# Splitting the x loads into head pairs, a second host layout of x for the residual add, and deeper tile pools

A Trainium2 kernel in Tile, reviewed for correctness before it was run.

## The reference

~~~python
import numpy as np
import jax
import jax.numpy as jnp
def _softmax(x, axis=-1):
    return jax.nn.softmax(x, axis=axis)
def _gelu(x):
    return jax.nn.gelu(x, approximate=True)
def _silu(x):
    return jax.nn.silu(x)
def _sigmoid(x):
    return jax.nn.sigmoid(x)
def _layernorm(x, axis=-1, eps=1e-05):
    m = jnp.mean(x, axis=axis, keepdims=True)
    v = jnp.var(x, axis=axis, keepdims=True)
    return (x - m) / jnp.sqrt(v + eps)
def _scatter_add(tgt, idx, src, axis=0):
    return tgt.at[idx].add(src)
def _segment_sum(src, seg, n):
    return jax.ops.segment_sum(src, seg, n)
kernel_name = 'mk_adaln_ffn_d1_seqx_r4_9f8172'
def setup_inputs(seed: int=0):
    np.random.seed(seed)
    _w = jnp.asarray
    def _rec_inputs():
        import jax
        import jax.numpy as jnp
        _rk = jax.random.key(seed)
        x = -0.0003929 + 0.9999 * jax.random.normal(jax.random.fold_in(_rk, 1), (64, 64, 1024), jnp.float32)
        _lenS = 64 - jax.random.randint(jax.random.fold_in(_rk, 7), (64,), 0, max(1, 64 // 4) + 1, jnp.int32)
        _lenS2 = 64 - jax.random.randint(jax.random.fold_in(_rk, 8), (64,), 0, max(1, 64 // 4) + 1, jnp.int32)
        itok_B_8_3872 = jax.random.randint(jax.random.fold_in(_rk, 11), (64,), 8, 3873, jnp.int32)
        return (x, itok_B_8_3872)
    x, itok_B_8_3872 = _rec_inputs()
    def _L0_cond_setup():
        import math
        import jax, jax.numpy as jnp
        import numpy as np
        H, N, B, L = (64, 64, 16, 1024)
        DT_MIN, DT_MAX = (0.001, 0.1)
        def _get_kernel(log_dt, C, log_A_real, A_imag, length):
            Cc = C[..., 0] + 1j * C[..., 1]
            dt = jnp.exp(log_dt)
            A = -jnp.exp(log_A_real) + 1j * A_imag
            dtA = A * dt[:, None]
            P = dtA[:, :, None] * jnp.arange(length, dtype=jnp.float32)
            Cs = Cc * (jnp.exp(dtA) - 1.0) / A
            K = 2.0 * jnp.einsum('hn,hnl->hl', Cs, jnp.exp(P)).real
            return K
        key = jax.random.key(seed)
        ks = jax.random.split(key, 6)
        u = jax.random.normal(ks[0], (B, H, L), dtype=jnp.float32)
        length = jax.random.randint(ks[1], (B,), 0, L)
        log_dt = jax.random.uniform(ks[2], (H,), dtype=jnp.float32) * (math.log(DT_MAX) - math.log(DT_MIN)) + math.log(DT_MIN)
        C = jax.random.normal(ks[3], (H, N, 2), dtype=jnp.float32)
        log_A_real = jnp.log(0.5 * jnp.ones((H, N), dtype=jnp.float32))
        A_imag = math.pi * jnp.broadcast_to(jnp.arange(N, dtype=jnp.float32), (H, N))
        D = jax.random.normal(ks[4], (H,), dtype=jnp.float32)
        return {'u': u, 'length': length, 'log_dt': log_dt, 'C': C, 'log_A_real': log_A_real, 'A_imag': A_imag, 'D': D}
    _L0_cond_all = _L0_cond_setup()
    _L0_cond_in = {k: v for k, v in _L0_cond_all.items() if k in ('log_dt', 'C', 'log_A_real', 'A_imag', 'D')}
    del _L0_cond_all
    def _L0_ffn_setup():
        import jax, jax.numpy as jnp
        import numpy as np
        BATCH, SEQ, D = (2, 512, 1024)
        K, TOPK, RANK = (64, 16, 16)
        ALPHA = 32.0
        SCALING = ALPHA / RANK
        key = jax.random.key(seed)
        k1, k2, k3, k4 = jax.random.split(key, 4)
        x = jax.random.normal(k1, (BATCH, SEQ, D), dtype=jnp.float32)
        A = jax.random.normal(k2, (K, RANK, D), dtype=jnp.float32) * 0.02
        B = jax.random.normal(k3, (K, D, RANK), dtype=jnp.float32) * 0.02
        Wr = jax.random.normal(k4, (K, D), dtype=jnp.float32) * 0.02
        return {'x': x, 'A': A, 'B': B, 'Wr': Wr}
    _L0_ffn_all = _L0_ffn_setup()
    _L0_ffn_in = {k: v for k, v in _L0_ffn_all.items() if k in ('A', 'B', 'Wr')}
    del _L0_ffn_all
    return {'x': x, 'itok_B_8_3872': itok_B_8_3872, 'L0_cond_log_dt': _L0_cond_in['log_dt'], 'L0_cond_C': _L0_cond_in['C'], 'L0_cond_log_A_real': _L0_cond_in['log_A_real'], 'L0_cond_A_imag': _L0_cond_in['A_imag'], 'L0_cond_D': _L0_cond_in['D'], 'L0_ffn_A': _L0_ffn_in['A'], 'L0_ffn_B': _L0_ffn_in['B'], 'L0_ffn_Wr': _L0_ffn_in['Wr']}
def reference(x, itok_B_8_3872, L0_cond_log_dt, L0_cond_C, L0_cond_log_A_real, L0_cond_A_imag, L0_cond_D, L0_ffn_A, L0_ffn_B, L0_ffn_Wr):
    import jax
    import jax.numpy as jnp
    def _L0_cond_ref(u, length, log_dt, C, log_A_real, A_imag, D):
        import math
        import jax, jax.numpy as jnp
        import numpy as np
        H, N, B, L = (64, 64, 16, 1024)
        DT_MIN, DT_MAX = (0.001, 0.1)
        def _get_kernel(log_dt, C, log_A_real, A_imag, length):
            Cc = C[..., 0] + 1j * C[..., 1]
            dt = jnp.exp(log_dt)
            A = -jnp.exp(log_A_real) + 1j * A_imag
            dtA = A * dt[:, None]
            P = dtA[:, :, None] * jnp.arange(length, dtype=jnp.float32)
            Cs = Cc * (jnp.exp(dtA) - 1.0) / A
            K = 2.0 * jnp.einsum('hn,hnl->hl', Cs, jnp.exp(P)).real
            return K
        Bq, Hq, Lq = u.shape
        mask = (jnp.arange(Lq) < length[:, None]).astype(u.dtype)
        u_m = u * mask[:, None, :]
        kernel = _get_kernel(log_dt, C, log_A_real, A_imag, Lq)
        n = 2 * Lq
        k_f = jnp.fft.rfft(kernel, n=n)
        u_f = jnp.fft.rfft(u_m, n=n)
        y = jnp.fft.irfft(u_f * k_f, n=n)[..., :Lq]
        y = y + u_m * D[:, None]
        return y * mask[:, None, :]
    def _L0_ffn_ref(x, A, B, Wr):
        import jax, jax.numpy as jnp
        import numpy as np
        BATCH, SEQ, D = (2, 512, 1024)
        K, TOPK, RANK = (64, 16, 16)
        ALPHA = 32.0
        SCALING = ALPHA / RANK
        prefix = x.shape[:-1]
        xf = x.reshape(-1, x.shape[-1])
        N = xf.shape[0]
        scores = xf @ Wr.T
        top_vals, top_idx = jax.lax.top_k(scores, TOPK)
        gates = jax.nn.softmax(top_vals, axis=-1)
        G = jnp.zeros((N, K), xf.dtype).at[jnp.arange(N)[:, None], top_idx].set(gates)
        h = jnp.einsum('nd,krd->nkr', xf, A)
        out = jnp.einsum('nkr,kdr->nd', h * G[:, :, None], B)
        return (out * SCALING).reshape(*prefix, -1)
    x = x + _L0_ffn_ref(_L0_cond_ref(x, itok_B_8_3872, L0_cond_log_dt, L0_cond_C, L0_cond_log_A_real, L0_cond_A_imag, L0_cond_D), L0_ffn_A, L0_ffn_B, L0_ffn_Wr)
    return x
_drawn_inputs = setup_inputs
def setup_inputs(seed=0):
    import zlib
    import numpy as np
    out = dict(_drawn_inputs(seed))
    spreads = {'L0_cond_log_A_real': (-0.6931471824645996, 0.2)}
    factors = {}
    for name, (base, spread) in spreads.items():
        noise = np.random.default_rng([zlib.crc32(name.encode()), seed]).standard_normal(out[name].shape)
        drawn = base * np.exp(spread * noise) if base else spread * noise
        out[name] = jnp.asarray(drawn.astype(out[name].dtype))
    for name, factor in factors.items():
        out[name] = (out[name] * factor).astype(out[name].dtype)
    return out
~~~

## The kernel before

This version passed the check below.

~~~python
import math
from contextlib import ExitStack
import numpy as np
import concourse.bacc as bacc
import concourse.bass as bass
import concourse.tile as tile
from concourse import mybir
from concourse.bass_utils import run_bass_kernel_spmd
from concourse.masks import make_identity
F32 = mybir.dt.float32
I32 = mybir.dt.int32
AF = mybir.ActivationFunctionType
ALU = mybir.AluOpType
AX = mybir.AxisListType
PSUM = bass.MemoryType.PSUM
P = 128
NB = 64
NH = 64
L = 1024
NBLK = L // P
NS = 64
NE = 64
RANK = 16
KC = NE * RANK // P
SCALING = 2.0
HG = 8
NG = NH // HG
TOK = HG * NB
NTT = TOK // P
LB = 64
LA = L // LB
NL = LB + 2 * LA
KROW = P - 1 + L
INV2PI = 1.0 / (2.0 * math.pi)
MAGIC = 12582912.0
C1 = 6.28125
C2 = round((2.0 * math.pi - C1) * 2.0**20) / 2.0**20
C3 = float(np.float32(2.0 * math.pi - C1 - C2))
PI_IN = 3.1415925
LOG2E = 1.4426950408889634
LN2_HI = 0.693359375
LN2_LO = float(np.float32(math.log(2.0) - 0.693359375))
SPLIT = 65.0
LOWEST = -3.0e38
def constants():
    c = np.zeros((P, 3 * NL + 1 + NBLK), np.float32)
    lv = np.concatenate([np.arange(LB), LB * np.arange(LA), LB * np.arange(LA)])
    first = np.concatenate([np.ones(LB + LA), np.zeros(LA)])
    cos = np.stack([first, np.concatenate([np.zeros(LB + LA), np.ones(LA)])])
    cos = np.repeat(cos, NS, axis=0)
    c[:, :NL] = lv
    c[:, NL : 2 * NL] = 0.25 * cos
    c[:, 2 * NL : 3 * NL] = (0.5 * math.pi) * cos
    c[:NS, 3 * NL] = 1.0
    c[NS:, 3 * NL] = -1.0
    c[:, 3 * NL + 1 :] = P * np.arange(NBLK)[None, :] + np.arange(P)[:, None]
    return c
def body(ctx: ExitStack, tc, x, lens, par, dvec, at, bm, wt, cst, out):
    nc = tc.nc
    V = nc.vector
    const = ctx.enter_context(tc.tile_pool(name="const", bufs=1))
    dram = ctx.enter_context(tc.tile_pool(name="dram", bufs=1, space=bass.MemoryType.DRAM))
    xp = ctx.enter_context(tc.tile_pool(name="xp", bufs=3))
    yp = ctx.enter_context(tc.tile_pool(name="yp", bufs=2))
    tp = ctx.enter_context(tc.tile_pool(name="tp", bufs=3))
    tabp = ctx.enter_context(tc.tile_pool(name="tabp", bufs=1))
    ps_c = ctx.enter_context(tc.tile_pool(name="ps_c", bufs=2, space=PSUM))
    ps_m = ctx.enter_context(tc.tile_pool(name="ps_m", bufs=3, space=PSUM))
    ps_k = ctx.enter_context(tc.tile_pool(name="ps_k", bufs=1, space=PSUM))
    ps_s = ctx.enter_context(tc.tile_pool(name="ps_s", bufs=1, space=PSUM))
    ps_g = ctx.enter_context(tc.tile_pool(name="ps_g", bufs=1, space=PSUM))
    par_sb = const.tile([P, 5, NH], F32, tag="par", name="par_sb")
    nc.sync.dma_start(par_sb, par)
    cst_sb = const.tile([P, 3 * NL + 1 + NBLK], F32, tag="cst", name="cst_sb")
    nc.scalar.dma_start(cst_sb, cst)
    d_sb = const.tile([1, NH], F32, tag="dvec", name="d_sb")
    nc.scalar.dma_start(d_sb, dvec)
    lens_sb = const.tile([P, NB], I32, tag="lens", name="lens_sb")
    nc.scalar.dma_start(lens_sb, lens.partition_broadcast(P))
    lv, qv, bv = (cst_sb[:, i * NL : (i + 1) * NL] for i in range(3))
    sgn = cst_sb[:, 3 * NL : 3 * NL + 1]
    feat = cst_sb[:, 3 * NL + 1 :]
    ident = const.tile([P, P], F32, tag="ident", name="ident")
    make_identity(nc, ident)
    krows = dram.tile([NH, KROW], F32, tag="krows", name="krows")
    zero = const.tile([NH, P - 1], F32, tag="zero", name="zero")
    nc.gpsimd.memset(zero, 0.0)
    nc.scalar.dma_start(krows[:, : P - 1], zero)
    x_tiles = {}
    def load_x(g):
        t = xp.tile([P, HG, NBLK * NB], F32, tag="x", name=f"x_{g}")
        for i in range(0, HG, 2):
            h = g * HG + i
            nc.sync.dma_start(t[:, i : i + 2, :], x[h : h + 2].rearrange("h p c -> p h c"))
        x_tiles[g] = t
    load_x(0)
    prep_ctx = ExitStack()
    prep = prep_ctx.enter_context(tc.tile_pool(name="prep", bufs=1))
    def new(name, w=NH, dtype=F32, keep=False):
        pool = const if keep else prep
        return pool.tile([P, w], dtype, tag=f"p_{name}", name=f"p_{name}")
    def tt(o, a, b, o_):
        V.tensor_tensor(out=o, in0=a, in1=b, op=o_)
        return o
    def ts(o, a, s1, o1, s2=None, o2=None):
        if o2 is None:
            V.tensor_scalar(out=o, in0=a, scalar1=s1, scalar2=None, op0=o1)
        else:
            V.tensor_scalar(out=o, in0=a, scalar1=s1, scalar2=s2, op0=o1, op1=o2)
        return o
    def stt(o, a, s, o1, b, o2):
        V.scalar_tensor_tensor(out=o, in0=a, scalar=s, in1=b, op0=o1, op1=o2)
        return o
    def exp_parts(xin, name, w):
        xc = ts(new(name + "x", w), xin, -87.0, ALU.max, 88.0, ALU.min)
        k = ts(new(name + "k", w), xc, LOG2E, ALU.mult)
        ts(k, k, MAGIC, ALU.add, MAGIC, ALU.subtract)
        stt(xc, k, -LN2_HI, ALU.mult, xc, ALU.add)
        stt(xc, k, -LN2_LO, ALU.mult, xc, ALU.add)
        q = ts(new(name + "q", w), xc, 1.0 / math.factorial(8), ALU.mult)
        for i in range(7, 0, -1):
            stt(q, q, 1.0 / math.factorial(i), ALU.add, xc, ALU.mult)
        s = new(name + "s", w, I32)
        ts(s, k, 127.0, ALU.add, 8388608.0, ALU.mult)
        return s.bitcast(F32), q
    def reduced(o, k, xh, xl, q, b):
        if q is None:
            ts(k, xh, INV2PI, ALU.mult)
        else:
            stt(k, xh, INV2PI, ALU.mult, q, ALU.add)
        yield
        ts(k, k, MAGIC, ALU.add, MAGIC, ALU.subtract)
        yield
        stt(o, k, -C1, ALU.mult, xh, ALU.add)
        yield
        stt(o, k, -C2, ALU.mult, o, ALU.add)
        yield
        if xl is not None:
            tt(o, o, xl, ALU.add)
            yield
        if b is not None:
            tt(o, o, b, ALU.add)
            yield
        stt(o, k, -C3, ALU.mult, o, ALU.add)
        yield
        ts(o, o, PI_IN, ALU.min, -PI_IN, ALU.max)
        yield
    log_both = par_sb[:, 0:2, :].rearrange("p a h -> p (a h)")
    a_im, c_re, c_im = (par_sb[:, i, :] for i in (2, 3, 4))
    s, q = exp_parts(log_both, "e", 2 * NH)
    both = new("both", 2 * NH)
    tt(both, s, q, ALU.mult)
    tt(both, both, s, ALU.add)
    dt = both[:, :NH]
    a_re = ts(new("are"), both[:, NH:], -1.0, ALU.mult)
    dt_re = tt(new("dtre", keep=True), a_re, dt, ALU.mult)
    theta = tt(new("theta"), a_im, dt, ALU.mult)
    th_hi = new("thhi", keep=True)
    th_lo = new("thlo", keep=True)
    ts(th_hi, theta, SPLIT, ALU.mult)
    tt(th_lo, th_hi, theta, ALU.subtract)
    tt(th_hi, th_hi, th_lo, ALU.subtract)
    tt(th_lo, theta, th_hi, ALU.subtract)
    s, q = exp_parts(dt_re, "f", NH)
    em1 = tt(new("em1"), s, q, ALU.mult)
    stt(em1, s, -1.0, ALU.add, em1, ALU.add)
    r = new("r")
    for _ in reduced(r, new("rk"), theta, None, None, None):
        pass
    sin = new("sin")
    nc.scalar.activation(sin, r, AF.Sin)
    s2 = new("s2")
    nc.scalar.activation(s2, r, AF.Sin, scale=0.5)
    tt(s2, s2, s2, ALU.mult)
    ts(s2, s2, 2.0, ALU.mult)
    e_im = stt(new("eim"), em1, 1.0, ALU.add, sin, ALU.mult)
    e_re = ts(new("ere"), s2, -1.0, ALU.mult, 1.0, ALU.add)
    tt(e_re, e_re, em1, ALU.mult)
    tt(e_re, e_re, s2, ALU.subtract)
    den = tt(new("den"), a_re, a_re, ALU.mult)
    t1 = tt(new("t1"), a_im, a_im, ALU.mult)
    tt(den, den, t1, ALU.add)
    rden = new("rden")
    V.reciprocal(rden, den)
    n_re = tt(new("nre"), e_re, a_re, ALU.mult)
    tt(t1, e_im, a_im, ALU.mult)
    tt(n_re, n_re, t1, ALU.add)
    n_im = tt(new("nim"), e_im, a_re, ALU.mult)
    tt(t1, e_re, a_im, ALU.mult)
    tt(n_im, n_im, t1, ALU.subtract)
    tt(n_re, n_re, rden, ALU.mult)
    tt(n_im, n_im, rden, ALU.mult)
    alpha = tt(new("alpha", keep=True), c_re, n_re, ALU.mult)
    tt(t1, c_im, n_im, ALU.mult)
    tt(alpha, alpha, t1, ALU.subtract)
    ts(alpha, alpha, sgn, ALU.mult, 2.0, ALU.mult)
    beta = tt(new("beta", keep=True), c_re, n_im, ALU.mult)
    tt(t1, c_im, n_re, ALU.mult)
    tt(beta, beta, t1, ALU.add)
    ts(beta, beta, -2.0, ALU.mult)
    prep_ctx.close()
    gp = ctx.enter_context(tc.tile_pool(name="gp", bufs=1))
    gxp = ctx.enter_context(tc.tile_pool(name="gxp", bufs=KC))
    op = ctx.enter_context(tc.tile_pool(name="op", bufs=2))
    lens_f = const.tile([P, NB], F32, tag="lensf", name="lens_f")
    V.tensor_copy(lens_f, lens_sb)
    mask = const.tile([P, NBLK, NB], F32, tag="mask", name="mask")
    tt(mask, feat.unsqueeze(2).to_broadcast([P, NBLK, NB]),
       lens_f.unsqueeze(1).to_broadcast([P, NBLK, NB]), ALU.is_lt)
    at_sb = const.tile([P, NBLK, NE * RANK], F32, tag="at", name="at_sb")
    bm_sb = const.tile([P, KC, L], F32, tag="bm", name="bm_sb")
    wt_sb = const.tile([P, NBLK, NE], F32, tag="wt", name="wt_sb")
    def load_weights():
        nc.scalar.dma_start(wt_sb, wt)
        for i in range(0, NBLK, 2):
            nc.scalar.dma_start(at_sb[:, i : i + 2, :], at[:, i : i + 2, :])
        for i in range(0, KC, 2):
            nc.scalar.dma_start(bm_sb[:, i : i + 2, :], bm[:, i : i + 2, :])
    tabs = {}
    def tables(g):
        hs = slice(g * HG, (g + 1) * HG)
        wide = [P, HG, NL]
        def cols(c):
            return c.unsqueeze(1).to_broadcast(wide)
        def heads(c, n=NL):
            return c[:, hs].unsqueeze(2).to_broadcast([P, HG, n])
        xh = tabp.tile(wide, F32, tag="xh", name=f"xh_{g}")
        xl = tabp.tile(wide, F32, tag="xl", name=f"xl_{g}")
        k = tabp.tile(wide, F32, tag="k", name=f"k_{g}")
        tt(xh, heads(dt_re), cols(lv), ALU.mult)
        w = tabp.tile(wide, F32, tag="w", name=f"w_{g}")
        nc.scalar.activation(w, xh, AF.Exp)
        yield
        xh = tabp.tile(wide, F32, tag="xh", name=f"xh2_{g}")
        tt(xh, heads(th_hi), cols(lv), ALU.mult)
        yield
        tt(xl, heads(th_lo), cols(lv), ALU.mult)
        yield
        yield from reduced(xh, k, xh, xl, cols(qv), cols(bv))
        nc.scalar.activation(xh, xh, AF.Sin)
        tt(w, w, xh, ALU.mult)
        yield
        v = tabp.tile([P, HG, LA], F32, tag="v", name=f"v_{g}")
        v2 = tabp.tile([P, HG, LA], F32, tag="v2", name=f"v2_{g}")
        tt(v, w[:, :, LB : LB + LA], heads(alpha, LA), ALU.mult)
        yield
        tt(v2, w[:, :, LB + LA :], heads(beta, LA), ALU.mult)
        yield
        tt(v, v, v2, ALU.add)
        tabs[g] = (w, v)
    t_tiles = {}
    def conv_kernels(g):
        w, v = tabs.pop(g)
        pk = ps_k.tile([LA, HG, LB], F32, tag="pk", name=f"pk_{g}")
        for i in range(HG):
            nc.tensor.matmul(pk[:, i, :], lhsT=v[:, i, :], rhs=w[:, i, :LB], start=True, stop=True)
        ks = tabp.tile([LA, HG, LB], F32, tag="ks", name=f"ks_{g}")
        nc.scalar.copy(ks, pk)
        h0 = g * HG
        tt(ks[0:1, :, 0:1], ks[0:1, :, 0:1], d_sb[0:1, h0 : h0 + HG].unsqueeze(2), ALU.add)
        nc.sync.dma_start(
            krows[h0 : h0 + HG, P - 1 :].rearrange("h (a b) -> a h b", b=LB), ks
        )
    def load_toeplitz(h):
        t = tp.tile([P, L], F32, tag="toep", name=f"toep_{h}")
        row = krows[h : h + 1, :]
        nc.sync.dma_start(t, bass.AP(row.tensor, row.offset, [[1, P], [1, L]]))
        t_tiles[h] = t
    def conv(g, steps):
        y = yp.tile([P, NBLK, HG, NB], F32, tag="y", name=f"y_{g}")
        xt = x_tiles[g]
        for i in range(HG):
            load_toeplitz(g * HG + i)
            t = t_tiles.pop(g * HG + i)
            pc = ps_c.tile([P, NBLK, NB], F32, tag="pc", name=f"pc_{g}_{i}")
            flat = pc.rearrange("p k b -> p (k b)")
            for d in range(NBLK):
                nc.tensor.matmul(
                    flat[:, d * NB :],
                    lhsT=t[:, d * P : (d + 1) * P],
                    rhs=xt[:, i, : (NBLK - d) * NB],
                    start=(d == 0),
                    stop=(d == NBLK - 1),
                )
            tt(y[:, :, i, :], pc, mask, ALU.mult)
            for _ in range(3):
                next(steps, None)
        for _ in steps:
            pass
        return y
    def gates(g, y):
        pscore = ps_s.tile([P, NTT, NE], F32, tag="psc", name=f"psc_{g}")
        yf = y.rearrange("p k h b -> p k (h b)")
        for t in range(NTT):
            for d in range(NBLK):
                nc.tensor.matmul(
                    pscore[:, t, :],
                    lhsT=yf[:, d, t * P : (t + 1) * P],
                    rhs=wt_sb[:, d, :],
                    start=(d == 0),
                    stop=(d == NBLK - 1),
                )
        sc = gp.tile([P, NTT, NE], F32, tag="sc", name=f"sc_{g}")
        V.tensor_copy(sc, pscore)
        m1 = gp.tile([P, NTT, 8], F32, tag="m1", name=f"m1_{g}")
        m2 = gp.tile([P, NTT, 8], F32, tag="m2", name=f"m2_{g}")
        sa = gp.tile([P, NTT, NE], F32, tag="sa", name=f"sa_{g}")
        sb = gp.tile([P, NTT, NE], F32, tag="sb", name=f"sb_{g}")
        for t in range(NTT):
            V.max(out=m1[:, t, :], in_=sc[:, t, :])
        for t in range(NTT):
            V.match_replace(out=sa[:, t, :], in_to_replace=m1[:, t, :], in_values=sc[:, t, :], imm_value=LOWEST)
        for t in range(NTT):
            V.max(out=m2[:, t, :], in_=sa[:, t, :])
        for t in range(NTT):
            V.match_replace(out=sb[:, t, :], in_to_replace=m2[:, t, :], in_values=sa[:, t, :], imm_value=LOWEST)
        tt(sb, sb, sc, ALU.not_equal)
        tt(sa, sc, m1[:, :, 0:1].to_broadcast([P, NTT, NE]), ALU.subtract)
        ex = sa
        nc.scalar.activation(ex, sa, AF.Exp)
        tt(ex, ex, sb, ALU.mult)
        den = gp.tile([P, NTT], F32, tag="den", name=f"den_{g}")
        V.tensor_reduce(den, ex, AX.X, ALU.add)
        rd = gp.tile([P, NTT], F32, tag="rd", name=f"rd_{g}")
        V.reciprocal(rd, den)
        tt(ex, ex, rd.unsqueeze(2).to_broadcast([P, NTT, NE]), ALU.mult)
        pg = ps_g.tile([NE, TOK], F32, tag="pg", name=f"pg_{g}")
        for t in range(NTT):
            nc.tensor.transpose(pg[:, t * P : (t + 1) * P], ex[:, t, :], ident)
        gt = gp.tile([NE, TOK], F32, tag="gt", name=f"gt_{g}")
        nc.scalar.copy(gt, pg)
        return gt
    def spread_gates(g, gt):
        spread = []
        n = P // RANK
        for c in range(KC):
            gx = gxp.tile([P, TOK], F32, tag="gx", name=f"gx_{g}_{c}")
            nc.scalar.dma_start(
                gx, gt[c * n : (c + 1) * n, :].unsqueeze(1).to_broadcast([n, RANK, TOK])
            )
            spread.append(gx)
        return spread
    def ffn(g, y, spread):
        yf = y.rearrange("p k h b -> p k (h b)")
        for c in range(KC):
            ph = ps_m.tile([P, TOK], F32, tag="pm", name=f"ph_{g}_{c}")
            for d in range(NBLK):
                nc.tensor.matmul(
                    ph,
                    lhsT=at_sb[:, d, c * P : (c + 1) * P],
                    rhs=yf[:, d, :],
                    start=(d == 0),
                    stop=(d == NBLK - 1),
                )
            tt(spread[c], ph, spread[c], ALU.mult)
        xt = x_tiles.pop(g)
        for d in range(NBLK):
            po = ps_m.tile([P, HG, NB], F32, tag="pm", name=f"po_{g}_{d}")
            for c in range(KC):
                nc.tensor.matmul(
                    po.rearrange("p h b -> p (h b)"),
                    lhsT=bm_sb[:, c, d * P : (d + 1) * P],
                    rhs=spread[c],
                    start=(c == 0),
                    stop=(c == KC - 1),
                )
            o = op.tile([P, HG, NB], F32, tag="o", name=f"o_{g}_{d}")
            stt(o, po, SCALING, ALU.mult, xt[:, :, d * NB : (d + 1) * NB], ALU.add)
            nc.scalar.dma_start(out[g, d], o.rearrange("p h b -> p (h b)"))
    def conv_and_gates(g):
        steps = tables(g + 1) if g + 1 < NG else iter(())
        y = conv(g, steps)
        gt = gates(g, y)
        if g + 1 < NG:
            conv_kernels(g + 1)
            load_x(g + 1)
        return y, gt
    for _ in tables(0):
        pass
    conv_kernels(0)
    load_weights()
    y, gt = conv_and_gates(0)
    for g in range(NG):
        spread = spread_gates(g, gt)
        coming = conv_and_gates(g + 1) if g + 1 < NG else (None, None)
        ffn(g, y, spread)
        y, gt = coming
def kernel(x, itok_B_8_3872, L0_cond_log_dt, L0_cond_C, L0_cond_log_A_real, L0_cond_A_imag,
           L0_cond_D, L0_ffn_A, L0_ffn_B, L0_ffn_Wr):
    x, lens, log_dt, C, lar, aim, D, A, B, Wr = (
        np.asarray(v) for v in (x, itok_B_8_3872, L0_cond_log_dt, L0_cond_C, L0_cond_log_A_real,
                                L0_cond_A_imag, L0_cond_D, L0_ffn_A, L0_ffn_B, L0_ffn_Wr))
    xr = x.reshape(NB, NH, NBLK, P)[..., ::-1].transpose(1, 3, 2, 0)
    par = np.stack([np.broadcast_to(log_dt[None, :], (NS, NH)), lar.T, aim.T, C[..., 0].T, C[..., 1].T], axis=1)
    arrays = {
        "x": xr.reshape(NH, P, NBLK * NB),
        "lens": lens,
        "par": np.concatenate([par, par], axis=0),
        "dvec": D.reshape(1, NH),
        "at": A.reshape(NE * RANK, NBLK, P).transpose(2, 1, 0),
        "bm": B.transpose(0, 2, 1).reshape(KC, P, NBLK, P)[..., ::-1].reshape(KC, P, L).transpose(1, 0, 2),
        "wt": Wr.reshape(NE, NBLK, P).transpose(2, 1, 0),
        "cst": constants(),
    }
    arrays = {f"in_{k}": np.ascontiguousarray(v) for k, v in arrays.items()}
    nc = bacc.Bacc("TRN2", target_bir_lowering=False, num_devices=1)
    args = [
        nc.dram_tensor(k, v.shape, mybir.dt.from_np(v.dtype), kind="ExternalInput").ap()
        for k, v in arrays.items()
    ]
    args.append(nc.dram_tensor("out", (NG, NBLK, P, TOK), F32, kind="ExternalOutput").ap())
    with tile.TileContext(nc) as tc, ExitStack() as ctx:
        body(ctx, tc, *args)
    r = run_bass_kernel_spmd(nc, [arrays], core_ids=[0])
    got = r.results[0]["out"].reshape(NG, NBLK, P, HG, NB)[:, :, ::-1]
    return np.ascontiguousarray(got.transpose(4, 0, 3, 1, 2)).reshape(NB, NH, L)
~~~

## The change

The change stops keeping a whole group of x in SBUF from the convolution until the residual add. The convolution now loads x two heads at a time, and the residual arrives separately through a host-permuted copy `xo`, loaded straight into the output tile. The SBUF this frees goes to more buffers for Toeplitz tiles, spread gates and output tiles, so that loads run further ahead of the matmuls. The residual loads are issued from GpSimd, whose queue is nearly idle.

~~~diff
--- before.py
+++ after.py
@@ -54,16 +54,16 @@
     c[:NS, 3 * NL] = 1.0
     c[NS:, 3 * NL] = -1.0
     c[:, 3 * NL + 1 :] = P * np.arange(NBLK)[None, :] + np.arange(P)[:, None]
     return c
-def body(ctx: ExitStack, tc, x, lens, par, dvec, at, bm, wt, cst, out):
+def body(ctx: ExitStack, tc, x, xo, lens, par, dvec, at, bm, wt, cst, out):
     nc = tc.nc
     V = nc.vector
     const = ctx.enter_context(tc.tile_pool(name="const", bufs=1))
     dram = ctx.enter_context(tc.tile_pool(name="dram", bufs=1, space=bass.MemoryType.DRAM))
-    xp = ctx.enter_context(tc.tile_pool(name="xp", bufs=3))
+    xp = ctx.enter_context(tc.tile_pool(name="xp", bufs=5))
     yp = ctx.enter_context(tc.tile_pool(name="yp", bufs=2))
-    tp = ctx.enter_context(tc.tile_pool(name="tp", bufs=3))
+    tp = ctx.enter_context(tc.tile_pool(name="tp", bufs=6))
     tabp = ctx.enter_context(tc.tile_pool(name="tabp", bufs=1))
     ps_c = ctx.enter_context(tc.tile_pool(name="ps_c", bufs=2, space=PSUM))
     ps_m = ctx.enter_context(tc.tile_pool(name="ps_m", bufs=3, space=PSUM))
     ps_k = ctx.enter_context(tc.tile_pool(name="ps_k", bufs=1, space=PSUM))
@@ -86,15 +86,14 @@
     zero = const.tile([NH, P - 1], F32, tag="zero", name="zero")
     nc.gpsimd.memset(zero, 0.0)
     nc.scalar.dma_start(krows[:, : P - 1], zero)
     x_tiles = {}
-    def load_x(g):
-        t = xp.tile([P, HG, NBLK * NB], F32, tag="x", name=f"x_{g}")
-        for i in range(0, HG, 2):
-            h = g * HG + i
-            nc.sync.dma_start(t[:, i : i + 2, :], x[h : h + 2].rearrange("h p c -> p h c"))
-        x_tiles[g] = t
+    def load_x(h):
+        t = xp.tile([P, 2, NBLK * NB], F32, tag="x", name=f"x_{h}")
+        nc.sync.dma_start(t, x[h : h + 2].rearrange("h p c -> p h c"))
+        x_tiles[h] = t
     load_x(0)
+    load_x(2)
     prep_ctx = ExitStack()
     prep = prep_ctx.enter_context(tc.tile_pool(name="prep", bufs=1))
     def new(name, w=NH, dtype=F32, keep=False):
         pool = const if keep else prep
@@ -199,10 +198,10 @@
     tt(beta, beta, t1, ALU.add)
     ts(beta, beta, -2.0, ALU.mult)
     prep_ctx.close()
     gp = ctx.enter_context(tc.tile_pool(name="gp", bufs=1))
-    gxp = ctx.enter_context(tc.tile_pool(name="gxp", bufs=KC))
-    op = ctx.enter_context(tc.tile_pool(name="op", bufs=2))
+    gxp = ctx.enter_context(tc.tile_pool(name="gxp", bufs=KC + 4))
+    op = ctx.enter_context(tc.tile_pool(name="op", bufs=4))
     lens_f = const.tile([P, NB], F32, tag="lensf", name="lens_f")
     V.tensor_copy(lens_f, lens_sb)
     mask = const.tile([P, NBLK, NB], F32, tag="mask", name="mask")
     tt(mask, feat.unsqueeze(2).to_broadcast([P, NBLK, NB]),
@@ -267,19 +266,23 @@
         nc.sync.dma_start(t, bass.AP(row.tensor, row.offset, [[1, P], [1, L]]))
         t_tiles[h] = t
     def conv(g, steps):
         y = yp.tile([P, NBLK, HG, NB], F32, tag="y", name=f"y_{g}")
-        xt = x_tiles[g]
         for i in range(HG):
-            load_toeplitz(g * HG + i)
-            t = t_tiles.pop(g * HG + i)
+            h = g * HG + i
+            if i % 2 == 0:
+                if h not in x_tiles:
+                    load_x(h)
+                xt = x_tiles.pop(h)
+            load_toeplitz(h)
+            t = t_tiles.pop(h)
             pc = ps_c.tile([P, NBLK, NB], F32, tag="pc", name=f"pc_{g}_{i}")
             flat = pc.rearrange("p k b -> p (k b)")
             for d in range(NBLK):
                 nc.tensor.matmul(
                     flat[:, d * NB :],
                     lhsT=t[:, d * P : (d + 1) * P],
-                    rhs=xt[:, i, : (NBLK - d) * NB],
+                    rhs=xt[:, i % 2, : (NBLK - d) * NB],
                     start=(d == 0),
                     stop=(d == NBLK - 1),
                 )
             tt(y[:, :, i, :], pc, mask, ALU.mult)
@@ -352,10 +355,11 @@
                     start=(d == 0),
                     stop=(d == NBLK - 1),
                 )
             tt(spread[c], ph, spread[c], ALU.mult)
-        xt = x_tiles.pop(g)
         for d in range(NBLK):
+            o = op.tile([P, HG, NB], F32, tag="o", name=f"o_{g}_{d}")
+            nc.gpsimd.dma_start(o.rearrange("p h b -> p (h b)"), xo[g, d])
             po = ps_m.tile([P, HG, NB], F32, tag="pm", name=f"po_{g}_{d}")
             for c in range(KC):
                 nc.tensor.matmul(
                     po.rearrange("p h b -> p (h b)"),
@@ -363,18 +367,16 @@
                     rhs=spread[c],
                     start=(c == 0),
                     stop=(c == KC - 1),
                 )
-            o = op.tile([P, HG, NB], F32, tag="o", name=f"o_{g}_{d}")
-            stt(o, po, SCALING, ALU.mult, xt[:, :, d * NB : (d + 1) * NB], ALU.add)
+            stt(o, po, SCALING, ALU.mult, o, ALU.add)
             nc.scalar.dma_start(out[g, d], o.rearrange("p h b -> p (h b)"))
     def conv_and_gates(g):
         steps = tables(g + 1) if g + 1 < NG else iter(())
         y = conv(g, steps)
         gt = gates(g, y)
         if g + 1 < NG:
             conv_kernels(g + 1)
-            load_x(g + 1)
         return y, gt
     for _ in tables(0):
         pass
     conv_kernels(0)
@@ -393,8 +395,9 @@
     xr = x.reshape(NB, NH, NBLK, P)[..., ::-1].transpose(1, 3, 2, 0)
     par = np.stack([np.broadcast_to(log_dt[None, :], (NS, NH)), lar.T, aim.T, C[..., 0].T, C[..., 1].T], axis=1)
     arrays = {
         "x": xr.reshape(NH, P, NBLK * NB),
+        "xo": xr.reshape(NG, HG, P, NBLK, NB).transpose(0, 3, 2, 1, 4).reshape(NG, NBLK, P, TOK),
         "lens": lens,
         "par": np.concatenate([par, par], axis=0),
         "dvec": D.reshape(1, NH),
         "at": A.reshape(NE * RANK, NBLK, P).transpose(2, 1, 0),
~~~

## The check

The check is the build for the chip, then a run in the instruction-level simulator with its race detector on. The run must end, and the outputs must be finite and agree with the reference within bounds. The ways it can end:

A. it passes
B. a data race: two accesses to the same memory (SBUF, PSUM or DRAM) that nothing orders, a PSUM bank conflict among them
C. a semaphore race: a wait that different increments can meet, or an increment or clear that is not ordered with a wait and can change what the wait sees
D. deadlock or hang: instructions wait on each other for ever, whether the build finds the cycle, the simulator stops, or the run times out
E. NaN or inf turns up in an output or on the way
F. wrong values: finite, but they differ from the reference by more than the check allows
G. a read of memory that was never written or still holds another tile's data, or an access out of bounds
H. the build refuses the kernel: no space, an operand or instruction that the hardware rules do not allow, or a check of the builder such as low-precision accumulation
I. the chip stops the program with an error

## The review, before the run

**SBUF space.** Bytes per partition after the change:
- `const` holds about 75,200, of which `at_sb` and `bm_sb` take 32,768 each.
- `xp` holds 5 × 4,096 = 20,480, where it held 49,152.
- `yp` holds 32,768 and `tp` holds 6 × 4,096 = 24,576.
- `tabp` holds 15,360 and `gp` about 5,440.
- `gxp` holds 12 × 2,048 = 24,576 and `op` holds 4 × 2,048 = 8,192.

The sum is about 206,600, against about 210,700 for the version that passed. The Trainium skill's SBUF page gives about 208 KiB (212,992 bytes) after the descriptor scratch. The `prep` pool is closed before `gp`, `gxp` and `op` open and is smaller than they are. PSUM is unchanged at 2+3+1+1+1 = 8 banks.

**Residual layout.** The old operand was `xt[:, :, d * NB : (d + 1) * NB]`, that is x[g·8+h][p, d·64+b]. `xr` has axes (NH, P, NBLK, NB). Reshaping to (NG, HG, P, NBLK, NB) and applying `transpose(0, 3, 2, 1, 4)` gives [g, d, p, h, b], flattened over (h, b). So `xo[g, d]` at (p, h·64+b) is the same element, in the order `o.rearrange("p h b -> p (h b)")` expects. The reversal inside the 128 block is already in `xr`.

**Argument order.** The dict puts `xo` second and `body` takes `x, xo, lens, ...`, so the positions agree.

**Output tile `o`.** The GpSimd DMA writes all 128 × 512 elements, `stt(o, po, SCALING, ALU.mult, o, ALU.add)` updates them in place, and the ACT-queue DMA stores them. All three accesses go through the tile, so the framework orders the load before the add and the add before the store. The load for the fifth `o` tile waits for the store of the first. Input and output of the add have identical patterns, with one PSUM and one SBUF operand. The DMA does not transpose, so GpSimd may issue it.

**x tiles.** `load_x(0)` and `load_x(2)` run early. `conv(0)` pops 0 and 2 and loads 4 and 6; every later even head is loaded on demand. `xt` persists into the odd trip, where `xt[:, i % 2, ...]` selects the second head. Each head is loaded and popped once. At most two tiles are live in program order, with five slots.

**Toeplitz tiles.** Six slots only let loads run further ahead. Each load still reads `krows`, a tracked DRAM tile, after `conv_kernels` writes that group's rows. Those rows are written once, so deeper prefetch adds no write-after-read hazard. The zero prefix is tracked the same way as before.

**Spread gates.** Twelve slots hold eight live tiles, so c = 0..3 of the next group can land while `ffn(g)` still reads the old eight. Tiles 4..7 wait for the release of the old 0..3, each after the last `po` matmul that reads it. `gt` has one buffer and is rewritten by `gates(g+1)` only after the spread DMAs of g, which precede it in the code.

**Deadlock.** The dangerous chain is on the ACT queue. A next-group gate load that waits for a `gxp` slot must not sit ahead of an `out` store that frees an `o` slot. That gate load's slot is released only after the last `po` matmul that reads the old tile, in the group's last `d` trip. Program order also places the stores first. In code order every tag needs no more slots than it has, so an acyclic order exists. The SP queue's pair and Toeplitz loads wait only on earlier matmuls.

**Numerics and uninitialised reads.** The arithmetic is the same fp32 arithmetic on the same values. Every new tile is fully written before it is read.

**Least trusted place.** It is the `o` tile, now shared by a GpSimd-issued load, an in-place DVE add and an ACT-issued store over 64 trips through 4 slots. DVE port contention can delay software descriptor generation, as the SBUF page says, but that costs only time.

Chances: A 93%, B 1.5%, C 0.5%, D 2%, E 0.3%, F 1%, G 0.5%, H 1%, I 0.2%.

Forecast: A

## The result

The version passed the check. It also gave the right result on a Trainium2 chip.

## Which parts matter

Each of these was run through the same check:

- the change without its part at lines 63 to 97 (from `xp = ctx.enter_context(tc.tile_pool(name="xp", bufs=3))`) of the kernel before: was refused by the build ("IndexError: slice (Some(64), Some(66), None) for dimension 0 is out of range [0, 64] for [64, 128, 512] /   line 388, in body: coming = conv_and_gates(g + 1) if g + 1 < NG else (None, None) /   line 376, in conv_and_gates: y = conv(g, steps)")

## Why

The version passed the check and gave the right result on a chip. The argument rests on the code, plus one run with a part left out.

**The index of `load_x`.** Its argument used to be a group and is now the first head of a pair. The new `conv` passes heads: `if h not in x_tiles: load_x(h)`.
- The run without the part at lines 63 to 97 kept the old helper, which slices from `h = g * HG + i`. The first trip of `conv(1)` passes 8, so the slice is `x[64:66]`. The build refused exactly that, for dimension 0 of 64 heads.
- With the new helper the heads are 0, 2, …, 62, so the last slice is `x[62:64]`.
- The old call `load_x(g + 1)` had no use left. `load_x(1)` would have loaded heads 1 and 2 into a tile that no even head ever pops (not run).

**The pair tile.** `xt = x_tiles.pop(h)` runs on even trips, and the odd trip reuses `xt` through `xt[:, i % 2, ...]`. Had the index stayed `i`, trip 2 would have indexed past a dimension of size 2. At most two of the five slots are live in code order.

**The residual.** `xo` is made from `xr`, so it carries the same reversal inside each 128-block as the old `xt`, as `bm`, and as the final `[:, :, ::-1]`. `transpose(0, 3, 2, 1, 4)` gives [g, d, p, h, b], the order in which `o` is read. Building it from `x` without the reversal would give finite wrong values (not run).

**The tile `o`.** It has three users: the GpSimd-queue load, the in-place `stt(o, po, SCALING, ALU.mult, o, ALU.add)`, and the store `nc.scalar.dma_start(out[g, d], ...)`. All three go through one tracked tile, so the load precedes the add and the add precedes the store. There are 64 trips over 4 slots, so each load from the fifth on waits for the store four trips earlier. After start-up (such as the memset of `zero`, which the ACT-queue store to `krows` waits for), the printed code issues nothing else from GpSimd.

**The ACT queue.** It carries the `out` stores of `ffn(g)` and, later in code, the gate loads of `spread_gates(g + 1, ...)`.
- With 12 slots, four gate loads of the next group fit beside the eight live tiles. The fifth needs the slot of the old `spread[0]`, whose last reader is a matmul of the `d = 7` trip.
- That matmul needs a `pm` slot, freed by the add of trip 4. That add needs its `o` load, which needs the store of trip 0.
- The stores of `ffn(g)` stand first in code order, so the chain is acyclic. That fifth gate load, queued ahead of the store of trip 0, would close a cycle.

**Space.** The pools come to about 206,600 bytes per partition, below the roughly 208 KiB that the Trainium skill's SBUF page gives as usable. The pair tiles pay for the deeper pools. With group tiles at three buffers and all the deeper pools, the sum would be about 235,000, which does not fit (not run).

**Not settled.** The left-out run changed the helper and the depths of `xp` and `tp` together and stopped on the index, so it says nothing of those depths. No run varies `gxp` or `op` alone, and no timing is shown.

## On a chip

The simulator pass leaves open how long the GpSimd-issued residual loads wait while the Vector engine holds the shared SBUF port pair, since descriptors for that path are written by GpSimd; this rests on the Trainium skill's SBUF page. The chip run shown settles correctness for that run, but nothing shown gives a time.

## The review in hindsight

The forecast was right. The steps that decided it were the element-by-element comparison of `xo[g, d]` with the old `xt[:, :, d * NB : (d + 1) * NB]`, the byte sum over all pools, and the ACT-queue chain between gate loads and `out` stores.

One sentence is loose: "The SP queue's pair and Toeplitz loads wait only on earlier matmuls." The SP queue also carries the store to `krows` in `conv_kernels`, and every Toeplitz load waits for that store, as the review itself says two paragraphs earlier. The order still holds, because that store stands in the code before the next group's Toeplitz loads and its inputs come from table steps drained in the previous `conv` (for group 0, in the loop over `tables(0)`). The deadlock paragraph should have counted it.

The review checked that each head is loaded and popped once, which covers the place where the run without lines 63 to 97 broke. It did not spell out that the helper's argument had changed from a group to a head.

## What to carry to other kernels

When a helper's index changes unit, such as group to head, check the definition, every caller and every key together, and compute the largest slice. Here the old definition with the new caller reached `x[64:66]` of 64 heads and the build refused it.

When pools are deepened in the same change, add up the bytes per partition of all pools that are open together and compare them with the usable size on the Trainium skill's SBUF page, not just the pools that were edited.
